# A change to a kernel

A Trainium2 kernel in raw Bass. Each change is traced through the code before it is run; then its result is given, and at the end why.

## The inputs

The reference program's inputs, by name, type and shape:

~~~text
L0_attn_u: float32 [8, 512, 128]
L0_attn_W_in: float32 [1064, 128]
L0_attn_conv_w: float32 [288, 1, 4]
L0_attn_conv_b: float32 [288]
L0_attn_dt_bias: float32 [8]
L0_attn_A_log: float32 [8]
L0_attn_D_param: float32 [8]
L0_attn_ln_gamma: float32 [256]
L0_attn_ln_beta: float32 [256]
L0_attn_W_gate: float32 [256, 256]
L0_attn_b_gate: float32 [256]
L0_attn_W_out: float32 [128, 512]
L0_ffn_shared_up: float32 [2, 64, 128]
L0_ffn_shared_down: float32 [2, 128, 64]
L0_ffn_routed_up: float32 [16, 64, 128]
L0_ffn_routed_down: float32 [16, 128, 64]
L0_ffn_router_w: float32 [16, 128]
L1_attn_Wq: float32 [128, 128]
L1_attn_bq: float32 [128]
L1_attn_Wk: float32 [128, 128]
L1_attn_bk: float32 [128]
L1_attn_Wv: float32 [128, 128]
L1_attn_bv: float32 [128]
L1_attn_Wo: float32 [128, 128]
L1_attn_bo: float32 [128]
L1_attn_g1: float32 [128]
L1_attn_b1: float32 [128]
L1_attn_W1: float32 [128, 512]
L1_attn_c1: float32 [512]
L1_attn_W2: float32 [512, 128]
L1_attn_c2: float32 [128]
L1_attn_g2: float32 [128]
L1_attn_b2: float32 [128]
L1_ffn_gate_w: float32 [8, 128]
L1_ffn_gate_b: float32 [8]
L1_ffn_w1: float32 [8, 512, 128]
L1_ffn_b1: float32 [8, 512]
L1_ffn_w2: float32 [8, 128, 512]
L1_ffn_b2: float32 [8, 128]
~~~

## The kernel

This version passes the check below. Parts that the changes do not touch are left out, as marked.

~~~python
from contextlib import ExitStack
import numpy as np
import concourse.bass as bass
from concourse import mybir
F32 = mybir.dt.float32
BF16 = mybir.dt.bfloat16
ALU = mybir.AluOpType
ACT = mybir.ActivationFunctionType
AXX = mybir.AxisListType.X
P = 128
BATCH, SEQ = 8, 512
TILES = SEQ // P
NT = BATCH * TILES
EPS = 1e-5
HEADS, HDIM, NSTATE, INNER, TAPS = 8, 32, 16, 256, 4
# ... lines 16 to 19 left out
GROUPS = 4
KEYS = 3 * WIN
FFN = 512
EXP1, EDIM1 = 8, 512
# ... lines 24 to 31 left out
    at, out = 0, {}
    for name, width in layout:
# ... lines 34 to 36 left out
def wait(eng, sem, value):
    if isinstance(value, int) and value <= 0:
        return
    eng.wait_ge(sem, value)
# ... lines 41 to 44 left out
def over_sequences(eng, body):
    body(0)
    with eng.Fori(1, BATCH) as n:
        body(n)
class Core:
    def __init__(self, nc, ctx):
        self.nc, self.ctx = nc, ctx
    def sb(self, name, shape, dt=F32):
        t = self.ctx.enter_context(self.nc.sbuf_tensor(name, shape, dt))
        return t
    def sem(self, name):
        return self.ctx.enter_context(self.nc.semaphore(name))
def norm_phase(nc, core, tag, x, x_loaded, w_small, n_small, n_exp, bias_row, logits, top8, xn_tokens):
    with ExitStack() as ctx:
        sb = lambda name, shape, dt=F32: ctx.enter_context(nc.sbuf_tensor(tag + name, shape, dt))
        sem = lambda name: ctx.enter_context(nc.semaphore(tag + name))
# ... lines 61 to 123 left out
            def _(pool):
                def sequence(n):
                    pool.wait_ge(mv_done, TILES * n + TILES)
                    wait(pool, xn_done, TILES * n)
                    nc.gpsimd.tensor_tensor(var_eps[:, :], mean_var[:, :, 1], core.eps[:, 0:TILES], ALU.add).then_inc(vareps_done, 1)
                    pool.wait_ge(vareps_done, n + 1)
                    nc.gpsimd.tensor_tensor(rstd[:, :], var_eps[:, :], core.minus_half[:, 0:TILES], ALU.pow).then_inc(rstd_done, 1)
                pool.wait_ge(core.params_in, core.params_count)
                over_sequences(pool, sequence)
# ... lines 133 to 154 left out
            def _(act):
                def sequence(n):
                    for c in range(TILES):
                        t = n * TILES + c
                        act.wait_ge(turned, t + 1)
                        wait(act, small_mm, t - TILES + 1)
                        nc.scalar.activation(xnT_tile[:, c, :], ps_turn[c % 2][:, 0:P], ACT.Copy).then_inc(xnT_done, 1)
                        nc.scalar.activation(core.xnT[:, bass.ds(t * P, P)], ps_turn[c % 2][:, 0:P], ACT.Copy).then_inc(xnT_done, 1)
                        if xn_tokens is not None:
                            nc.scalar.activation(xn_tokens[:, bass.ds(t * P, P)], xn[:, c, :], ACT.Copy).then_inc(xnT_done, 1)
                over_sequences(act, sequence)
def routing0_phase(nc, core, logits, top8, dt_bias, a_log):
    with ExitStack() as ctx:
        sb = lambda name, shape, dt=F32: ctx.enter_context(nc.sbuf_tensor("r0_" + name, shape, dt))
        sem = lambda name: ctx.enter_context(nc.semaphore("r0_" + name))
# ... lines 170 to 237 left out
            def _(act):
                act.wait_ge(dve_step, 1)
                nc.scalar.activation(one_plus[:, :, :], pre[:, :, :], ACT.Abs).then_inc(abs_done, 1)
                act.wait_ge(abs_done, 1)
                nc.scalar.activation(small_exp[:, :, :], one_plus[:, :, :], ACT.Exp, scale=-1.0).then_inc(act_ready, 1)
                nc.scalar.activation(a_exp[:, :], a_log, ACT.Exp).then_inc(act_ready, 1)
                act.wait_ge(dve_step, 2)
                nc.scalar.activation(shifted[:, :, :], shifted[:, :, :], ACT.Exp).then_inc(act_ready, 1)
                act.wait_ge(dve_step, 10)
                nc.scalar.activation(log_1p[:, :, :], one_plus[:, :, :], ACT.Ln).then_inc(act_ready, 1)
                act.wait_ge(sums_copied, 2)
                nc.scalar.activation(core.exp_cum[:, :, :], core.cum[:, :, :], ACT.Exp).then_inc(act_ready, 1)
                nc.scalar.activation(flat(core.exp_total), core.bank[1][:, 0:NT * HEADS], ACT.Exp).then_inc(act_ready, 1)
                nc.scalar.activation(core.w_end[:, :, :], core.w_end[:, :, :], ACT.Exp).then_inc(act_ready, 1)
            @block.tensor
            def _(pe):
                pe.wait_ge(decay_ready, 1)
                nc.tensor.matmul(core.bank[0][:, 0:NT * HEADS], core.upper[:, :], flat(decay), start=True, stop=True).then_inc(sums_ready, 1)
                nc.tensor.matmul(core.bank[1][:, 0:NT * HEADS], core.ones[:, :], flat(decay), start=True, stop=True).then_inc(sums_ready, 1)
def experts0_phase(nc, core, w_up, w_down):
    with ExitStack() as ctx:
        sb = lambda name, shape, dt=F32: ctx.enter_context(nc.sbuf_tensor("m0_" + name, shape, dt))
        sem = lambda name: ctx.enter_context(nc.semaphore("m0_" + name))
# ... lines 261 to 263 left out
        up_done, gelu_done, gates_in, spread_done, gated_done, down_done, added = (
# ... lines 265 to 270 left out
        with nc.Block() as block:
# ... lines 272 to 308 left out
            def _(act):
                def sequence(n):
                    for m in range(UPS):
                        act.wait_ge(up_done, n * UPS + m + 1)
                        if m == 0:
                            wait(act, down_done, (n - 1) * UPS + 1)
                            out = gated[:, 0, :]
                        else:
                            wait(act, gated_done, n * ROUTED + m - 2)
                            out = hidden[:, (m - 1) % 2, :]
                        nc.scalar.activation(out, ps_up[m % 3][:, :], ACT.Gelu).then_inc(gelu_done, 1)
                over_sequences(act, sequence)
            @block.gpsimd
            def _(pool):
                def sequence(n):
                    for m in range(1, UPS):
                        wait(pool, spread_done, n * ROUTED + m - 2)
                        nc.gpsimd.tensor_copy(
                            gates[:, (m - 1) % 2, :, :].rearrange("p c (e u) -> p c e u", e=2),
                            core.gates0[:, bass.ds(n * TILES, TILES), 2 * (m - 1):2 * m].unsqueeze(3).to_broadcast(
                                [P, TILES, 2, EDIM0])).then_inc(gates_in, 1)
                over_sequences(pool, sequence)
            @block.vector
            def _(dve):
                def add(n):
                    dve.wait_ge(down_done, (n + 1) * UPS)
                    here = core.x[:, bass.ds(n * SEQ, SEQ)]
# ... lines 336 to 347 left out
def skip_phase(nc, core, w_zx, w_out):
    with ExitStack() as ctx:
        sb = lambda name, shape, dt=F32: ctx.enter_context(nc.sbuf_tensor("sk_" + name, shape, dt))
        sem = lambda name: ctx.enter_context(nc.semaphore("sk_" + name))
        silu = sb("silu", [P, 2, SEQ])
        skip = sb("skip", [P, 2, SEQ])
        in_done, silu_done, skip_done, out_done, added = (
# ... lines 355 to 357 left out
        with nc.Block() as block:
# ... lines 359 to 382 left out
            def _(act):
                def sequence(n):
                    for k in range(2):
                        act.wait_ge(in_done, 4 * n + 2 * k + 1)
                        wait(act, skip_done, 2 * (n - 1) + k + 1)
                        nc.scalar.activation(silu[:, k, :], ps_in[2 * k][:, :], ACT.Silu).then_inc(silu_done, 1)
                over_sequences(act, sequence)
            @block.vector
            def _(dve):
                def add(n):
                    dve.wait_ge(out_done, n + 1)
                    here = core.x[:, bass.ds(n * SEQ, SEQ)]
                    nc.vector.tensor_tensor(here, ps_out[:, :], here, ALU.add).then_inc(added, 1)
                def sequence(n):
                    wait(dve, out_done, n)
# ... lines 398 to 405 left out
def conv_phase(nc, core, w_xbc, conv_w, conv_b):
    with ExitStack() as ctx:
        sb = lambda name, shape, dt=F32: ctx.enter_context(nc.sbuf_tensor("cv_" + name, shape, dt))
        sem = lambda name: ctx.enter_context(nc.semaphore("cv_" + name))
# ... lines 410 to 415 left out
        pads_zero, in_done, first_tap, taps_done, silu_done, turned, kept = (
            sem("pads_zero"), sem("in_done"), sem("first_tap"), sem("taps_done"), sem("silu_done"), sem("turned"), sem("kept"))
        ps_in = core.bank[0:3]
        ps_turn = core.bank[3:5]
        with nc.Block() as block:
            @block.tensor
            def _(pe):
                def project(n):
                    for m in range(3):
                        wait(pe, first_tap, 3 * (n - 1) + m + 1)
                        nc.tensor.matmul(ps_in[m][:, :], w_xbc[:, m * P:(m + 1) * P],
                                         core.xnT[:, bass.ds(n * SEQ, SEQ)], start=True, stop=True).then_inc(in_done, 1)
# ... lines 428 to 488 left out
def ssm_phase(nc, core, w_gate, w_out, gamma, beta, b_gate, d_param):
    with ExitStack() as ctx:
        sb = lambda name, shape, dt=F32: ctx.enter_context(nc.sbuf_tensor("ss_" + name, shape, dt))
        sem = lambda name: ctx.enter_context(nc.semaphore("ss_" + name))
# ... lines 493 to 516 left out
        s = type("Sems", (), {k: sem(k) for k in names.split()})
# ... lines 518 to 521 left out
        HALF = HEADS // 2
# ... lines 523 to 525 left out
        with nc.Block() as block:
            @block.gpsimd
            def _(pool):
                def prepare(n, c):
# ... lines 530 to 538 left out
                    wait(pool, s.y_done, t - 1)
# ... lines 540 to 557 left out
                def steps(n):
                    for c in range(TILES):
                        if live(n, c, 0):
                            prepare(n, c)
                        if live(n, c, 2):
                            root(*back(n, c, 2))
# ... lines 564 to 566 left out
            def _(pe):
# ... lines 568 to 603 left out
                def gate(n):
                    pe.wait_ge(s.yT_done, 2 * TILES * (n + 1))
                    pe.wait_ge(s.added, n + 1)
# ... lines 607 to 611 left out
                def out(n):
# ... lines 613 to 618 left out
                    last.then_inc(s.out_done, 1)
                def steps(n):
                    for c in range(TILES):
                        if live(n, c, 0):
                            chunk(n, c)
                        ready = c == TILES - 1 and live(n, 0, 1)
                        if ready:
                            gate(n - 1)
                        if live(n, c, 1):
                            outputs(*back(n, c, 1))
                        if ready:
                            out(n - 1)
                        if live(n, c, 3):
                            turn(*back(n, c, 3))
                pe.sem_inc(s.out_done, 1)
# ... lines 634 to 637 left out
            def _(act):
                def exponentials(n, c):
                    t = tile(n, c)
                    for half in range(2):
                        act.wait_ge(s.diff_done, 2 * t + half + 1)
                        here = mix[:, half * HALF:(half + 1) * HALF, :]
                        nc.scalar.activation(here, here, ACT.Exp).then_inc(s.exp_done, 1)
# ... lines 645 to 652 left out
                def squash(n):
                    act.wait_ge(s.out_done, n + 1)
# ... lines 655 to 658 left out
                def steps(n):
                    for c in range(TILES):
                        if live(n, c, 0):
                            exponentials(n, c)
                        if c == TILES - 1 and live(n, 0, 1):
                            squash(n - 1)
                        if live(n, c, 3):
                            keep(*back(n, c, 3))
# ... lines 667 to 670 left out
            def _(dve):
                dve.sem_inc(s.added, 1)
                nc.vector.tensor_scalar(half_bias[:, :], b_gate, 0.5, None, ALU.mult).then_inc(s.halves_ready, 1)
                nc.vector.tensor_scalar(half_out[:, :], w_out[:, 2 * P:4 * P], 0.5, None, ALU.mult).then_inc(s.halves_ready, 1)
                def differences(n, c):
                    t = tile(n, c)
                    for half in range(2):
                        wait(dve, s.weights_done, 2 * (t - 1) + half + 1)
                        dve.wait_ge(s.spread_done, 2 * t + half + 1)
                        here = core.cum[:, bass.ds(t, 1), half * HALF:(half + 1) * HALF].rearrange("p o h -> p (o h)")
                        nc.vector.tensor_tensor(mix[:, half * HALF:(half + 1) * HALF, :],
                                                ps_spread[half][:, :].rearrange("p (h t) -> p h t", h=HALF),
                                                here.unsqueeze(2).to_broadcast([P, HALF, P]), ALU.subtract).then_inc(s.diff_done, 1)
# ... lines 684 to 686 left out
                def update_state(n, c):
# ... lines 688 to 694 left out
                    nc.vector.tensor_tensor(new.rearrange("p (h d) -> p h d", h=HEADS), old.rearrange("p (h d) -> p h d", h=HEADS),
                                            fade.unsqueeze(2).to_broadcast([NSTATE, HEADS, HDIM]), ALU.mult).then_inc(s.scaled_done, 1)
                    dve.wait_ge(s.scaled_done, 2 * n + c)
                    nc.vector.tensor_tensor(new, ps_state[0:NSTATE, 0:INNER], new, ALU.add).then_inc(s.state_done, 1)
                def finish(n, c):
                    t = tile(n, c)
                    b = c % 2
                    here = y[:, b, :]
# ... lines 703 to 705 left out
                    if c:
                        fade = core.exp_cum[:, bass.ds(t, 1), :].rearrange("p o h -> p (o h)")
                        nc.vector.tensor_tensor(here.rearrange("p (h d) -> p h d", h=HEADS),
                                                ps_y[:, INNER:2 * INNER].rearrange("p (h d) -> p h d", h=HEADS),
                                                fade.unsqueeze(2).to_broadcast([P, HEADS, HDIM]), ALU.mult).then_inc(s.inter_done, 1)
                        dve.wait_ge(s.inter_done, 6 * n + 2 * c - 1)
                        nc.vector.tensor_tensor(here, here, x_d[:, b, :], ALU.add).then_inc(s.inter_done, 1)
                        dve.wait_ge(s.inter_done, 6 * n + 2 * c)
                        nc.vector.tensor_tensor(here, ps_y[:, 0:INNER], here, ALU.add).then_inc(s.y_free, 1)
                    else:
                        nc.vector.tensor_tensor(here, ps_y[:, 0:INNER], x_d[:, b, :], ALU.add).then_inc(s.y_free, 1)
                    dve.wait_ge(s.y_free, t + 1)
                    nc.vector.bn_stats(stats[:, b, :], here).then_inc(s.y_done, 1)
                    dve.wait_ge(s.y_done, t + 1)
# ... lines 720 to 743 left out
                def add(n):
                    dve.wait_ge(s.out_done, n + 2)
                    here = core.x[:, bass.ds(n * SEQ, SEQ)]
                    nc.vector.tensor_tensor(here, ps_out[:, :], here, ALU.add).then_inc(s.added, 1)
# ... lines 748 to 767 left out
def attention_phase(nc, core, wq, wk, wv, bq, bk, bv, head_mask, same_head, one_hot, key_mask):
    with ExitStack() as ctx:
        sb = lambda name, shape, dt=F32: ctx.enter_context(nc.sbuf_tensor("at_" + name, shape, dt))
        sem = lambda name: ctx.enter_context(nc.semaphore("at_" + name))
        STEPS = TILES * GROUPS
        BT = P // WIN
        RING = 4
# ... lines 775 to 788 left out
        s = type("Sems", (), {k: sem(k) for k in names.split()})
# ... lines 790 to 810 left out
        with nc.Block() as block:
            @block.gpsimd
            def _(pool):
                half = q_spread[:, 2:4, :, :, :]
                nc.gpsimd.memset(half.rearrange("p g b h q -> p (g b h q)"), 0.0).then_inc(s.cleared, 1)
                def repeat_tokens(n, j):
                    t = TILES * n + j
                    wait(pool, s.v_mm, t - TILES + 1 if isinstance(n, int) else TILES * (n - 1) + j + 1)
                    wait(pool, s.q_done, GROUPS * (t - 1))
                    nc.gpsimd.tensor_copy(x_rep[:, j * BT:(j + 1) * BT, :, :],
                                          core.xnT[:, bass.ds(t * P, P)].rearrange("p (b q) -> p b q", q=WIN)
                                          .unsqueeze(2).to_broadcast([P, BT, GROUPS, WIN])).then_inc(s.x_ready, 1)
                def spread_queries(n, j):
                    pool.wait_ge(s.q_rows_done, TILES * n + j + 1)
                    wait(pool, s.score_mm, STEPS * n + GROUPS * (j - 3))
                    pool.wait_ge(s.x_ready, min(TILES * n + j + 2, NT) if isinstance(n, int) else TILES * n + j + 2)
                    for g in range(GROUPS):
                        rows = slice(WIN * g, WIN * g + WIN)
                        all_heads = [WIN, BT, GROUPS, WIN]
                        wait(pool, s.q_done, GROUPS * (TILES * n + j) + g)
                        nc.gpsimd.tensor_tensor(
# ... lines 832 to 837 stand in the diff
                            repeat_tokens(n, j)
# ... lines 839 to 846 stand in the diff
                sp.dma_start(kT[:, :, :].rearrange("p g k -> p (g k)"), key_mask).then_inc(s.keys_in, 16)
            @block.tensor
            def _(pe):
                def keys_queries(n, j):
                    t = TILES * n + j
# ... lines 852 to 862 left out
                def scores(n, u):
# ... lines 864 to 866 left out
                    if g == 0:
                        pe.wait_ge(s.q_done, GROUPS * (TILES * n + j + 1))
# ... lines 869 to 896 left out
                def steps(n):
                    for u in range(STEPS):
                        if tile := tile_due(n, u, 0):
                            keys_queries(*tile)
                        if tile := tile_due(n, u, VALUES):
                            values(*tile)
                        if step := step_due(n, u, SCORES):
                            scores(*step)
                        if step := step_due(n, u, WEIGH):
                            weigh_values(*step)
# ... lines 907 to 910 left out
            def _(act):
                def keys_queries(n, j):
                    t = TILES * n + j
                    act.wait_ge(s.kq_mm, t + 1)
                    wait(act, s.score_mm, STEPS * n + GROUPS * (j - 2))
# ... lines 916 to 919 left out
                    wait(act, s.q_done, GROUPS * (t - 1))
                    nc.scalar.activation(q_rows[:, j % 2, :], ps_kq[:, P:2 * P], ACT.Identity, bias=bq).then_inc(s.q_rows_done, 1)
                def exponential(n, u):
                    act.wait_ge(s.diff_done, n * STEPS + u + 1)
                    here = probs[:, u % RING, :]
                    nc.scalar.activation(here, here, ACT.Exp).then_inc(s.exp_done, 1)
                def pack(n, j):
                    t = TILES * n + j
                    act.wait_ge(s.pv_mm, GROUPS * (t + 1))
# ... lines 929 to 936 left out
                def final(n, j):
                    t = TILES * n + j
                    act.wait_ge(s.attended_done, t + 2)
                    nc.scalar.activation(core.xnT[:, bass.ds(t * P, P)], attended[:, j % 2, :], ACT.Identity, bias=bv).then_inc(s.final_done, 1)
                def steps(n):
                    for u in range(STEPS):
                        if tile := tile_due(n, u, 0):
                            keys_queries(*tile)
                        if step := step_due(n, u, SCORES):
                            exponential(*step)
                        if tile := tile_due(n, u, PACK):
                            pack(*tile)
                        if tile := tile_due(n, u, FINAL):
                            final(*tile)
                act.sem_inc(s.final_done, 1)
                act.wait_ge(s.keys_in, 16)
                act.wait_ge(s.cleared, 2)
# ... lines 954 to 958 left out
            def _(dve):
                dve.wait_ge(core.params1_in, core.params1_count)
                nc.vector.memset(q_spread[:, 0:2, :, :, :].rearrange("p g b h q -> p (g b h q)"), 0.0).then_inc(s.cleared, 1)
                dve.wait_ge(s.cleared, 2)
# ... lines 963 to 966 left out
                nc.vector.tensor_copy(v_ones[:, :, WIN:], heads.to_broadcast([P, BLOCKS * GROUPS, WIN])).then_inc(s.set_up, 1)
                def values(n, j):
                    t = TILES * n + j
                    dve.wait_ge(s.v_mm, t + 1)
                    wait(dve, s.pv_mm, STEPS * n + GROUPS * (j - 2))
                    nc.vector.tensor_tensor(v_ones[:, j * STEPS:(j + 1) * STEPS, 0:WIN], ps_v[:, :].rearrange("k (a d) -> k a d", d=WIN),
                                            heads.to_broadcast([P, STEPS, WIN]), ALU.mult).then_inc(s.v_done, 1)
# ... lines 974 to 1000 left out
                def steps(n):
                    for u in range(STEPS):
                        if tile := tile_due(n, u, VALUES_OUT):
                            values(*tile)
                        if step := step_due(n, u, SCORES):
                            maximum(*step)
                        if step := step_due(n, u, TURN):
                            turn(*step)
                        if step := step_due(n, u, SCORES):
                            differences(*step)
                        if tile := tile_due(n, u, DIVIDE):
                            divide(*tile)
                over_sequences(dve, steps)
                steps(BATCH)
def mlp_phase(nc, core, wo, w_f1, w_f2, c1, bo, g1, b1, c2, g2, b2):
    with ExitStack() as ctx:
        sb = lambda name, shape, dt=F32: ctx.enter_context(nc.sbuf_tensor("ml_" + name, shape, dt))
        sem = lambda name: ctx.enter_context(nc.semaphore("ml_" + name))
# ... lines 1019 to 1032 left out
        s = type("Sems", (), {k: sem(k) for k in names.split()})
        raw_done, stats_done, mv_done, vareps_done, rstd_done, norm_done = (
            [sem(f"{k}{i}") for i in range(2)] for k in ("raw_done", "stats_done", "mv_done", "vareps_done", "rstd_done", "norm_done"))
# ... lines 1036 to 1039 left out
        here = lambda t, n: t[:, bass.ds(n * SEQ, SEQ)].rearrange("p (c d) -> p c d", c=TILES)
        with nc.Block() as block:
            @block.gpsimd
            def _(pool):
                def inputs(n):
                    wait(pool, s.wo_mm, n)
                    nc.gpsimd.tensor_copy(aT[:, :], core.xnT[:, bass.ds(n * SEQ, SEQ)]).then_inc(s.a_ready, 1)
                    wait(pool, raw_done[0], n)
                    nc.gpsimd.tensor_copy(base[:, :, :], here(core.xn2, n)).then_inc(s.base_part, 1)
# ... lines 1049 to 1072 left out
                def steps(n):
                    if live(n, 0, 0):
                        inputs(n)
                        root(n, 0)
                        scale_h(n)
                    if live(n, 0, 1):
                        root(n - 1, 1)
                        finish(n - 1)
# ... lines 1081 to 1109 left out
                def steps(n):
                    if live(n, 0, 0):
                        project(n)
                    if live(n, 0, 1):
                        mlp(n - 1)
# ... lines 1115 to 1117 left out
            def _(act):
                def steps(n):
                    act.wait_ge(s.turned, n + 1)
                    nc.scalar.activation(hT[:, :], ps_turn[:, :], ACT.Copy).then_inc(s.hT_done, 1)
                    wait(act, s.f2_mm, n)
                    for m in range(HID):
                        act.wait_ge(s.f1_mm, HID * n + m + 1)
                        nc.scalar.activation(hidden[:, m, :], ps_f1[m % 2][:, :], ACT.Gelu_apprx_tanh,
                                             bias=c1[:, m:m + 1]).then_inc(s.gelu_done, 1)
                over_sequences(act, steps)
            @block.vector
            def _(dve):
# ... lines 1130 to 1150 left out
                def second(n):
# ... lines 1152 to 1158 left out
                    nc.vector.tensor_tensor(here(core.x, n), here(core.x, n), raw[1][:, :, :], ALU.add).then_inc(s.added, 1)
                    dve.wait_ge(s.added, n + 1)
                def steps(n):
                    if live(n, 0, 0):
                        first(n)
                    if live(n, 0, 1):
# ... lines 1165 to 1171 stand in the diff
        at_w1, n_w1 = columns(W1)
        at_c1, n_c1 = columns(C1)
        at_r1, n_r1 = columns(R1)
        w1 = lsb("w1", [P, n_w1])
        c1 = lsb("c1", [P, n_c1 + GROUPS + 2 * WIN])
        r1 = lsb("r1", [P, n_r1])
        core.xn2 = lsb("xn2", [P, NT * P])
        logits = lsb("logits1", [P, NT, EXP1])
        top8 = lsb("top1", [P, NT, 8])
        core.params1_in, core.params1_count = lsem("params1_in"), 48
        W = lambda name: w1[:, at_w1[name][0]:at_w1[name][1]]
        C = lambda name: c1[:, at_c1[name][0]:at_c1[name][1]]
        R = lambda name: r1[:, at_r1[name][0]:at_r1[name][1]]
        with nc.Block() as block:
            @block.sync
            def _(sp):
                sp.dma_start(w1[:, :], ins["w1"]).then_inc(core.params1_in, 16)
# ... lines 1189 to 1200 stand in the diff
    key_mask = np.zeros((GROUPS, WIN, GROUPS, BLOCKS + 2, WIN), np.float32)
    for g in range(GROUPS):
        for which, r in enumerate([r for r in range(GROUPS) if r != g]):
            for blk in range(which, BLOCKS, 3):
                key_mask[r, :, g, blk] = np.where((key >= query) & (blk > 0), 0.0, -1e30)
                key_mask[r, :, g, blk + 2] = np.where((key <= query) & (blk < BLOCKS - 1), 0.0, -1e30)
    head_mask = ((channel[:, None] // AHD) % GROUPS == np.arange(GROUPS)) / np.sqrt(AHD)
# ... lines 1208 to 1221 left out
SLOTS = NT + EXP1 - 1
HID1 = EDIM1 // P
RING = 3
def places_phase(nc, core, logits, top8):
    with ExitStack() as ctx:
        sb = lambda name, shape, dt=F32: ctx.enter_context(nc.sbuf_tensor("pl_" + name, shape, dt))
        sem = lambda name: ctx.enter_context(nc.semaphore("pl_" + name))
# ... lines 1229 to 1232 left out
        before = sb("before", [P, EXP1, NT])
        over = sb("over", [P, EXP1, NT])
        tiles_of = sb("tiles_of", [P, EXP1])
        tiles_to = sb("tiles_to", [P, EXP1])
        start = sb("start", [P, EXP1])
        passed = sb("passed", [P, SLOTS, EXP1])
        slot_e = sb("slot_e", [P, SLOTS])
        place = sb("place", [P, NT])
        dve_step, chosen_done, counted = sem("dve_step"), sem("chosen_done"), sem("counted")
        flat = lambda t: t[:, :, :].rearrange("p a b -> p (a b)")
# ... lines 1243 to 1248 stand in the diff
            @block.vector
            def _(dve):
                count = [0]
                def step(ins):
                    count[0] += 1
# ... lines 1254 to 1259 stand in the diff
                nc.vector.scalar_tensor_tensor(flat(chosen), flat(order), 1.0, flat(chosen), ALU.is_le, ALU.mult).then_inc(chosen_done, 1)
                dve.wait_ge(counted, 2)
                step(nc.vector.tensor_copy(counts[:, :, :], core.bank[1][:, 0:NT * EXP1].rearrange("p (t e) -> p e t", e=EXP1)))
                scan(flat(before), core.restart32, flat(counts))
                step(tt(over[:, :, :], before[:, :, NT - 1:NT].to_broadcast([P, EXP1, NT]),
                        core.multiples.unsqueeze(1).to_broadcast([P, EXP1, NT]), ALU.is_gt))
                step(nc.vector.tensor_reduce(tiles_of[:, :], over[:, :, :], AXX, ALU.add))
                step(tt(before[:, :, :], before[:, :, :], counts[:, :, :], ALU.subtract))
                scan(tiles_to[:, :], core.ones[:, 0:EXP1], tiles_of[:, :])
                step(tt(start[:, :], tiles_to[:, :], tiles_of[:, :], ALU.subtract))
                step(nc.vector.tensor_scalar(start[:, :], start[:, :], float(P), None, ALU.mult))
                step(tt(before[:, :, :], before[:, :, :], start[:, :].unsqueeze(2).to_broadcast([P, EXP1, NT]), ALU.add))
                step(tt(order[:, :, :], core.bank[0][:, 0:NT * EXP1].rearrange("p (t e) -> p t e", e=EXP1),
                        before[:, :, :].rearrange("p e t -> p t e"), ALU.add))
                step(tt(order[:, :, :], order[:, :, :], chosen[:, :, :], ALU.mult))
                step(nc.vector.tensor_reduce(place[:, :], order[:, :, :], AXX, ALU.add))
                step(nc.vector.tensor_copy(core.place[:, :], place[:, :]))
                step(tt(passed[:, :, :], core.slot_numbers.unsqueeze(2).to_broadcast([P, SLOTS, EXP1]),
                        tiles_to[:, :].unsqueeze(1).to_broadcast([P, SLOTS, EXP1]), ALU.is_ge))
# ... lines 1279 to 1296 stand in the diff
        sem = lambda name: ctx.enter_context(nc.semaphore("e1_" + name))
        x = sb("x", [P, RING, P])
        xT = sb("xT", [P, RING, P])
        up = sb("up", [P, RING, EDIM1])
        hT = sb("hT", [P, RING, EDIM1])
        y = sb("y", [P, RING, P])
        names = "x_turned xT_done up_mm up_done up_turned hT_done down_mm y_done"
        s = type("Sems", (), {k: sem(k) for k in names.split()})
        x_in = [sem(f"x_in{u}") for u in range(RING)]
        y_out = [sem(f"y_out{u}") for u in range(RING)]
        ps_x, ps_up, ps_h, ps_y = core.bank[0], core.bank[1:4], core.bank[4:7], core.bank[7]
        ROUNDS = SLOTS // RING
        expert_of = lambda eng, slot: eng.value_load(core.slot_expert[0:1, bass.ds(slot, 1)], min_val=0, max_val=EXP1 - 1)
        def going(r, u, lag):
            return not isinstance(r, int) or 0 <= r * RING + u - lag < SLOTS
        def rounds(eng, body):
            body(0)
            body(1)
            with eng.Fori(2, ROUNDS) as r:
                body(r)
# ... lines 1317 to 1336 stand in the diff
                    slot = r * RING + u
                    pe.wait_ge(x_in[u], 16 * (r + 1))
                    wait(pe, s.xT_done, slot)
                    nc.tensor.transpose(ps_x[:, 0:P], x[:, u, :], core.ident).then_inc(s.x_turned, 1)
                def widen(r, u):
                    slot = r * RING + u
                    e = expert_of(pe, slot)
                    pe.wait_ge(s.xT_done, slot + 1)
                    wait(pe, s.up_done, slot - RING + 1)
                    nc.tensor.matmul(ps_up[u][:, :], xT[:, u, :], w_up[:, bass.ds(e * EDIM1, EDIM1)], start=True, stop=True).then_inc(s.up_mm, 1)
                def turn_up(r, u):
                    slot = r * RING + u
                    pe.wait_ge(s.up_done, slot + 1)
                    wait(pe, s.hT_done, slot - RING + 1)
# ... lines 1351 to 1353 left out
                def narrow(r, u):
                    slot = r * RING + u
                    e = expert_of(pe, slot)
                    pe.wait_ge(s.hT_done, slot + 1)
                    if not isinstance(slot, int) or slot:
                        pe.wait_ge(s.y_done, slot + 1)
                    for k in range(HID1):
                        last = nc.tensor.matmul(ps_y[:, 0:P], hT[:, u, k * P:(k + 1) * P], w_down[:, bass.ds((e * HID1 + k) * P, P)],
                                                start=(k == 0), stop=(k == HID1 - 1))
                    last.then_inc(s.down_mm, 1)
                def steps(r):
                    for u in range(RING):
# ... lines 1366 to 1371 stand in the diff
            def _(act):
                def steps(r):
                    for u in range(RING):
                        if going(r, u, 0):
                            slot = r * RING + u
                            act.wait_ge(s.x_turned, slot + 1)
                            wait(act, s.up_mm, slot - RING + 1)
                            nc.scalar.activation(xT[:, u, :], ps_x[:, 0:P], ACT.Copy).then_inc(s.xT_done, 1)
                        if going(r, u, 2):
                            q, v = r + (u - 2) // RING, (u - 2) % RING
                            slot = q * RING + v
                            act.wait_ge(s.up_turned, slot + 1)
                            wait(act, s.down_mm, slot - RING + 1)
                            nc.scalar.activation(hT[:, v, :], ps_h[v][:, :], ACT.Relu).then_inc(s.hT_done, 1)
                rounds(act, steps)
                steps(ROUNDS)
# ... lines 1388 to 1393 stand in the diff
                    dve.wait_ge(s.up_mm, slot + 1)
                    wait(dve, s.up_turned, slot - RING + 1)
                    nc.vector.tensor_tensor(up[:, u, :], ps_up[u][:, :], b_up[:, bass.ds(e * EDIM1, EDIM1)], ALU.add).then_inc(s.up_done, 1)
                def bias_down(r, u):
                    slot = r * RING + u
                    e = expert_of(dve, slot)
                    dve.wait_ge(s.down_mm, slot + 1)
                    if not isinstance(r, int) or r:
                        wait(dve, y_out[u], 16 * r)
                    nc.vector.tensor_tensor(y[:, u, :], ps_y[:, 0:P], b_down[:, bass.ds(e * P, P)], ALU.add).then_inc(s.y_done, 1)
                def steps(r):
                    for u in range(RING):
                        if going(r, u, 1):
                            bias_up(r + (u - 1) // RING, (u - 1) % RING)
                        if going(r, u, 3):
# ... lines 1409 to 1468 stand in the diff
    multiples = np.zeros(width)
    multiples[:NT] = np.arange(NT) * P
    return {
        "more_consts": np.concatenate([np.triu(np.ones((P, P)), 1), row(np.arange(width) % EXP1 != 0, width),
                                       row(np.arange(width) % NT != 0, width), row(multiples, width), row(np.arange(SLOTS), SLOTS)],
                                      1).astype(np.float32),
        "w_up1": a["L1_ffn_w1"].transpose(2, 0, 1).reshape(P, -1),
        "w_down1": a["L1_ffn_w2"].transpose(0, 2, 1).reshape(EXP1 * HID1, P, P).transpose(1, 0, 2).reshape(P, -1),
        "b_up1": a["L1_ffn_b1"].reshape(-1),
# ... lines 1478 to 1480 left out
def build(nc, ins, out, last_phase=99):
    with ExitStack() as ctx:
        core = Core(nc, ctx)
        sb, sem = core.sb, core.sem
        core.banks = ctx.enter_context(nc.psum_tensor("banks", [P, 8, 512], F32))
        core.bank = [core.banks[:, i, :] for i in range(8)]
        core.x = sb("x", [P, NT * P])
        core.xnT = sb("xnT", [P, NT * P])
# ... lines 1489 to 1492 left out
        c0 = sb("c0", [P, n_c0])
        r0 = sb("r0", [P, n_r0])
        consts = sb("consts", [P, 4 * P])
        core.ident, core.upper, core.ones = consts[:, 0:P], consts[:, P:2 * P], consts[:, 2 * P:3 * P]
        core.minus_half, core.eps = consts[:, 3 * P:3 * P + 64], consts[:, 3 * P + 64:4 * P]
# ... lines 1498 to 1504 stand in the diff
        R = lambda name: r0[:, at_r0[name][0]:at_r0[name][1]]
        x_rows = ins["x"].rearrange("b (c p) d -> p (b c) d", p=P)
        out_rows = out.rearrange("b (c p) d -> p (b c) d", p=P)
        def load_x(sp, n):
            sp.dma_start(core.x[:, n * SEQ:(n + 1) * SEQ].rearrange("p (c d) -> p c d", d=P),
                         x_rows[:, n * TILES:(n + 1) * TILES, :]).then_inc(x_in[min(n, 1)], 16)
        with nc.Block() as block:
            @block.sync
            def _(sp):
                load_x(sp, 0)
                sp.dma_start(consts[:, :], ins["consts"]).then_inc(core.params_in, 16)
                sp.dma_start(core.restart[:, :], ins["restart"]).then_inc(core.params_in, 16)
                sp.dma_start(c0[:, :], ins["c0"]).then_inc(core.params_in, 16)
                sp.dma_start(r0[:, :], ins["r0"].partition_broadcast(P)).then_inc(core.params_in, 16)
                sp.dma_start(w0[:, :], ins["w0"]).then_inc(core.params_in, 16)
                for n in range(1, BATCH):
                    load_x(sp, n)
        with ExitStack() as layer:
            lsb = lambda name, shape, dt=F32: layer.enter_context(nc.sbuf_tensor(name, shape, dt))
# ... lines 1524 to 1529 left out
            with ExitStack() as routing:
                logits = routing.enter_context(nc.sbuf_tensor("logits0", [P, NT, EXP0 + HEADS], F32))
                top8 = routing.enter_context(nc.sbuf_tensor("top0", [P, NT, 8], F32))
                norm_phase(nc, core, "n0_", core.x, x_in, W("w_small0"), EXP0 + HEADS, EXP0, None, logits, top8, None)
                routing0_phase(nc, core, logits, top8, R("dt_bias"), R("a_log"))
            if last_phase >= 1:
                experts0_phase(nc, core, W("w_up0"), W("w_down0"))
            if last_phase >= 2:
                skip_phase(nc, core, W("w_zx"), W("w_out"))
            if last_phase >= 3:
                core.x_tokens = lsb("x_tokens", [P, NT, INNER + NSTATE])
                core.b_rows = lsb("b_rows", [NSTATE, 2, NT * P])
# ... lines 1542 to 1548 stand in the diff
                for n in range(BATCH):
                    sp.dma_start(out_rows[:, n * TILES:(n + 1) * TILES, :],
                                 core.x[:, n * SEQ:(n + 1) * SEQ].rearrange("p (c d) -> p c d", d=P)).then_inc(out_done, 16)
                sp.wait_ge(out_done, 16 * BATCH)
def kernel(**inputs):
    import concourse.bacc as bacc
    from concourse.bass_utils import run_bass_kernel_spmd
    a = {k: np.asarray(v) for k, v in inputs.items()}
    def pack(layout, parts):
        cols, width = columns(layout)
# ... lines 1559 to 1593 left out
    ins = {k[3:]: nc.dram_tensor(k, v.shape, mybir.dt.from_np(v.dtype), kind="ExternalInput").ap() for k, v in arrays.items()}
# ... lines 1595 to 1598 left out
~~~

## The check

Each version is built for the chip and then run in the instruction-level simulator with its race detector on. The run must end, and the outputs must be finite and agree with the reference within bounds. A version can fail by a data race, a semaphore race, a deadlock, NaN or inf, wrong values, a read of memory that it has not written, or a refusal by the build. The simulator fills memory that was never written with NaN and refuses most reads of bytes that still belong to an earlier tile.

## Change 1, to the kernel above

~~~diff
--- before.py
+++ after.py
@@ -832,6 +832,8 @@
                             q_spread[rows, g, j * BT:(j + 1) * BT, :, :],
                             q_rows[rows, j % 2, :].rearrange("p (b q) -> p b q", q=WIN).unsqueeze(2).to_broadcast(all_heads),
                             head_mask[rows, :].unsqueeze(1).unsqueeze(3).to_broadcast(all_heads), ALU.mult).then_inc(s.q_done, 1)
+                SENDING = 4
+                A_TILE = NT // (SENDING * TILES)
                 def steps(n):
                     for j in range(TILES):
                         if live(n, j, 0):
@@ -839,8 +841,19 @@
                         if live(n, j, 1):
                             if isinstance(n, int) and n == 0 and j == 1:
                                 pool.wait_ge(s.set_up, 5)
+                            if isinstance(n, int):
+                                pool.wait_ge(core.scattered, 16 * A_TILE * (n * TILES + j))
                             spread_queries(*back(n, j, 1))
-                over_sequences(pool, steps)
+                        if isinstance(n, int) and n < SENDING:
+                            if n == 0 and j == 0:
+                                pool.wait_ge(core.cleared, 16)
+                            for i in range(A_TILE):
+                                scatter_tile(nc, core, (n * TILES + j) * A_TILE + i)
+                for n in range(SENDING):
+                    steps(n)
+                pool.wait_ge(core.scattered, 16 * NT)
+                with pool.Fori(SENDING, BATCH) as n:
+                    steps(n)
                 spread_queries(BATCH - 1, TILES - 1)
             @block.sync
             def _(sp):
@@ -1165,7 +1178,7 @@
                         second(n - 1)
                 over_sequences(dve, steps)
                 steps(BATCH)
-def layer1(nc, core, ins, last_phase):
+def layer1(nc, core, ins, out_rows):
     with ExitStack() as layer:
         lsb = lambda name, shape, dt=F32: layer.enter_context(nc.sbuf_tensor(name, shape, dt))
         lsem = lambda name: layer.enter_context(nc.semaphore(name))
@@ -1189,12 +1202,15 @@
                 sp.dma_start(c1[:, :], ins["c1"]).then_inc(core.params1_in, 16)
                 sp.dma_start(r1[:, :], ins["r1"].partition_broadcast(P)).then_inc(core.params1_in, 16)
                 sp.wait_ge(core.params1_in, 48)
+        routing1(nc, core, ins, layer, logits, top8)
         norm_phase(nc, core, "n1_", core.x, None, W("w_small1"), EXP1, EXP1, R("gate_b"), logits, top8, core.xn2)
+        places_phase(nc, core, logits, top8)
         attention_phase(nc, core, W("wq"), W("wk"), W("wv"), C("bq"), C("bk"), C("bv"), c1[:, n_c1:n_c1 + GROUPS],
                         c1[:, n_c1 + GROUPS:n_c1 + GROUPS + WIN], c1[:, n_c1 + GROUPS + WIN:], ins["key_mask"])
+        experts1_load(nc, core, ins, layer)
         mlp_phase(nc, core, W("wo"), W("w_f1"), W("w_f2"), C("c1"), R("bo"), R("g1"), R("b1"), R("c2"), R("g2"), R("b2"))
-        if last_phase >= 6:
-            experts1(nc, core, ins, layer, logits, top8)
+        experts1_phase(nc, core, core.sorted_x, core.sorted_y, *core.expert_weights)
+        gather_phase(nc, core, out_rows)
 def layer1_arrays(a, pack, slices):
     channel = np.arange(P)
     query, key = np.arange(WIN)[:, None], np.arange(WIN)[None, :]
@@ -1243,6 +1259,7 @@
         with nc.Block() as block:
             @block.tensor
             def _(pe):
+                pe.wait_ge(core.more_in, 16)
                 pe.wait_ge(chosen_done, 1)
                 nc.tensor.matmul(core.bank[0][:, 0:NT * EXP1], core.strict, flat(chosen), start=True, stop=True).then_inc(counted, 1)
                 nc.tensor.matmul(core.bank[1][:, 0:NT * EXP1], core.ones, flat(chosen), start=True, stop=True).then_inc(counted, 1)
@@ -1254,6 +1271,7 @@
                     ins.then_inc(dve_step, 1)
                     dve.wait_ge(dve_step, count[0])
                 tt = nc.vector.tensor_tensor
+                dve.wait_ge(core.more_in, 16)
                 scan = lambda out, keep, data: step(nc.vector.tensor_tensor_scan(out, keep, data, 0.0, ALU.mult, ALU.add))
                 step(tt(chosen[:, :, :], logits[:, :, :], top8[:, :, 0:1].to_broadcast(E), ALU.is_equal))
                 scan(flat(order), core.restart8, flat(chosen))
@@ -1279,18 +1297,6 @@
                 step(nc.vector.tensor_reduce(slot_e[:, :], passed[:, :, :], AXX, ALU.add))
                 step(nc.vector.tensor_scalar(slot_e[:, :], slot_e[:, :], float(EXP1 - 1), None, ALU.min))
                 step(nc.vector.tensor_copy(core.slot_expert[:, :], slot_e[:, :]))
-def scatter_phase(nc, core, sorted_x):
-    with ExitStack() as ctx:
-        scattered = ctx.enter_context(nc.semaphore("scattered"))
-        with nc.Block() as block:
-            @block.gpsimd
-            def _(pool):
-                pool.wait_ge(core.cleared, 16)
-                for t in range(NT):
-                    nc.gpsimd.indirect_dma_start(
-                        out=sorted_x, out_offset=bass.IndirectOffsetOnAxis(ap=core.place[:, t:t + 1], axis=0),
-                        in_=core.xn2[:, t * P:(t + 1) * P], in_offset=None).then_inc(scattered, 16)
-                pool.wait_ge(scattered, 16 * NT)
 def experts1_phase(nc, core, sorted_x, sorted_y, w_up, w_down, b_up, b_down):
     with ExitStack() as ctx:
         sb = lambda name, shape, dt=F32: ctx.enter_context(nc.sbuf_tensor("e1_" + name, shape, dt))
@@ -1317,20 +1323,24 @@
         with nc.Block() as block:
             @block.sync
             def _(sp):
+                sp.wait_ge(core.scattered, 16 * NT)
                 def steps(r):
                     for u in range(RING):
                         if going(r, u, 0):
                             slot = r * RING + u
                             wait(sp, s.x_turned, slot - RING + 1)
                             sp.dma_start(x[:, u, :], sorted_x[bass.ds(slot * P, P), :]).then_inc(x_in[u], 16)
-                        if going(r, u, RING):
-                            slot = (r - 1) * RING + u
-                            sp.wait_ge(s.y_done, slot + 2)
-                            sp.dma_start(sorted_y[bass.ds(slot * P, P), :], y[:, u, :]).then_inc(y_out[u], 16)
                 rounds(sp, steps)
-                steps(ROUNDS)
+            @block.gpsimd
+            def _(pool):
+                def steps(r):
+                    for u in range(RING):
+                        slot = r * RING + u
+                        pool.wait_ge(s.y_done, slot + 2)
+                        pool.dma_start(sorted_y[bass.ds(slot * P, P), :], y[:, u, :]).then_inc(y_out[u], 16)
+                rounds(pool, steps)
                 for u in range(RING):
-                    sp.wait_ge(y_out[u], 16 * ROUNDS)
+                    pool.wait_ge(y_out[u], 16 * ROUNDS)
             @block.tensor
             def _(pe):
                 def turn(r, u):
@@ -1366,6 +1376,7 @@
                         for lag, what in ((0, turn), (1, widen), (2, turn_up), (3, narrow)):
                             if going(r, u, lag):
                                 what(r + (u - lag) // RING, (u - lag) % RING)
+                pe.wait_ge(core.experts_in, 16 * 4)
                 rounds(pe, steps)
                 steps(ROUNDS)
             @block.scalar
@@ -1388,6 +1399,7 @@
             @block.vector
             def _(dve):
                 dve.sem_inc(s.y_done, 1)
+                dve.wait_ge(core.experts_in, 16 * 4)
                 def bias_up(r, u):
                     slot = r * RING + u
                     e = expert_of(dve, slot)
@@ -1409,60 +1421,72 @@
                             bias_down(r - 1, u)
                 rounds(dve, steps)
                 steps(ROUNDS)
-def gather_phase(nc, core, sorted_y):
+def gather_phase(nc, core, out_rows):
     with ExitStack() as ctx:
         gathered = [ctx.enter_context(nc.semaphore(f"gathered{n}")) for n in range(BATCH)]
+        added, out_done = ctx.enter_context(nc.semaphore("added")), ctx.enter_context(nc.semaphore("out_done"))
         with nc.Block() as block:
             @block.gpsimd
             def _(pool):
                 for t in range(NT):
                     nc.gpsimd.indirect_dma_start(
-                        out=core.xn2[:, t * P:(t + 1) * P], out_offset=None, in_=sorted_y,
+                        out=core.xn2[:, t * P:(t + 1) * P], out_offset=None, in_=core.sorted_y,
                         in_offset=bass.IndirectOffsetOnAxis(ap=core.place[:, t:t + 1], axis=0)).then_inc(gathered[t // TILES], 16)
             @block.vector
             def _(dve):
                 for n in range(BATCH):
                     here = slice(n * SEQ, (n + 1) * SEQ)
                     dve.wait_ge(gathered[n], 16 * TILES)
-                    nc.vector.tensor_tensor(core.x[:, here], core.x[:, here], core.xn2[:, here], ALU.add)
-def experts1(nc, core, ins, layer, logits, top8):
+                    nc.vector.tensor_tensor(core.x[:, here], core.x[:, here], core.xn2[:, here], ALU.add).then_inc(added, 1)
+            @block.sync
+            def _(sp):
+                for n in range(BATCH):
+                    sp.wait_ge(added, n + 1)
+                    sp.dma_start(out_rows[:, n * TILES:(n + 1) * TILES, :],
+                                 core.x[:, n * SEQ:(n + 1) * SEQ].rearrange("p (c d) -> p c d", d=P)).then_inc(out_done, 16)
+                sp.wait_ge(out_done, 16 * BATCH)
+def routing1(nc, core, ins, layer, logits, top8):
     lsb = lambda name, shape, dt=F32: layer.enter_context(nc.sbuf_tensor(name, shape, dt))
-    w_up = lsb("w_up1", [P, EXP1 * EDIM1])
-    w_down = lsb("w_down1", [P, EXP1 * EDIM1])
-    b_up = lsb("b_up1", [P, EXP1 * EDIM1])
-    b_down = lsb("b_down1", [P, EXP1 * P])
     more = lsb("more_consts", [P, P + 3 * NT * EXP1 + SLOTS])
     zeros = lsb("zeros", [P, P])
     core.place = lsb("place", [P, NT], mybir.dt.uint32)
     core.slot_expert = lsb("slot_expert", [P, SLOTS], mybir.dt.int32)
-    loaded, zero_set = layer.enter_context(nc.semaphore("experts_in")), layer.enter_context(nc.semaphore("zero_set"))
+    core.more_in, zero_set = layer.enter_context(nc.semaphore("more_in")), layer.enter_context(nc.semaphore("zero_set"))
     core.cleared = layer.enter_context(nc.semaphore("cleared"))
-    sorted_x = nc.dram_tensor("sorted_x", (SLOTS * P, P), F32, kind="Internal").ap()
-    sorted_y = nc.dram_tensor("sorted_y", (SLOTS * P, P), F32, kind="Internal").ap()
+    core.scattered = layer.enter_context(nc.semaphore("scattered"))
+    core.sorted_x = nc.dram_tensor("sorted_x", (SLOTS * P, P), F32, kind="Internal").ap()
+    core.sorted_y = nc.dram_tensor("sorted_y", (SLOTS * P, P), F32, kind="Internal").ap()
     with nc.Block() as block:
         @block.vector
         def _(dve):
             nc.vector.memset(zeros[:, :], 0.0).then_inc(zero_set, 1)
         @block.sync
         def _(sp):
-            sp.dma_start(more[:, :], ins["more_consts"]).then_inc(loaded, 16)
+            sp.dma_start(more[:, :], ins["more_consts"]).then_inc(core.more_in, 16)
             sp.wait_ge(zero_set, 1)
-            sp.dma_start(sorted_x.rearrange("(s p) d -> p s d", p=P), zeros[:, :].unsqueeze(1).to_broadcast([P, SLOTS, P])).then_inc(core.cleared, 16)
-            sp.dma_start(w_up[:, :], ins["w_up1"]).then_inc(loaded, 16)
-            sp.dma_start(w_down[:, :], ins["w_down1"]).then_inc(loaded, 16)
-            sp.dma_start(b_up[:, :], ins["b_up1"].partition_broadcast(P)).then_inc(loaded, 16)
-            sp.dma_start(b_down[:, :], ins["b_down1"].partition_broadcast(P)).then_inc(loaded, 16)
-            sp.wait_ge(loaded, 80)
+            sp.dma_start(core.sorted_x.rearrange("(s p) d -> p s d", p=P),
+                         zeros[:, :].unsqueeze(1).to_broadcast([P, SLOTS, P])).then_inc(core.cleared, 16)
     core.strict = more[:, 0:P]
     width = NT * EXP1
     core.restart8 = more[:, P:P + width]
     core.restart32 = more[:, P + width:P + 2 * width]
     core.multiples = more[:, P + 2 * width:P + 2 * width + NT]
     core.slot_numbers = more[:, P + 3 * width:P + 3 * width + SLOTS]
-    places_phase(nc, core, logits, top8)
-    scatter_phase(nc, core, sorted_x)
-    experts1_phase(nc, core, sorted_x, sorted_y, w_up, w_down, b_up, b_down)
-    gather_phase(nc, core, sorted_y)
+def scatter_tile(nc, core, t):
+    nc.gpsimd.indirect_dma_start(
+        out=core.sorted_x, out_offset=bass.IndirectOffsetOnAxis(ap=core.place[:, t:t + 1], axis=0),
+        in_=core.xn2[:, t * P:(t + 1) * P], in_offset=None).then_inc(core.scattered, 16)
+def experts1_load(nc, core, ins, layer):
+    lsb = lambda name, shape, dt=F32: layer.enter_context(nc.sbuf_tensor(name, shape, dt))
+    widths = {"w_up1": EXP1 * EDIM1, "w_down1": EXP1 * EDIM1, "b_up1": EXP1 * EDIM1, "b_down1": EXP1 * P}
+    core.expert_weights = [lsb(name, [P, width]) for name, width in widths.items()]
+    core.experts_in = layer.enter_context(nc.semaphore("experts_in"))
+    with nc.Block() as block:
+        @block.sync
+        def _(sp):
+            for name, to in zip(widths, core.expert_weights):
+                source = ins[name].partition_broadcast(P) if name.startswith("b_") else ins[name]
+                sp.dma_start(to[:, :], source).then_inc(core.experts_in, 16)
 def experts1_arrays(a):
     row = lambda v, n: np.broadcast_to(np.asarray(v, np.float32), (P, n))
     width = NT * EXP1
@@ -1498,7 +1522,7 @@
         core.spare = sb("spare", [P, 1])
         core.restart = sb("restart", [P, NT * EXP0])
         x_in = [sem("x_in_first"), sem("x_in_rest")]
-        core.params_in, out_done = sem("params_in"), sem("out_done")
+        core.params_in, out_done = sem("params_in"), sem("x_out_done")
         core.params_count = 16 * 5
         W = lambda name: w0[:, at_w0[name][0]:at_w0[name][1]]
         C = lambda name: c0[:, at_c0[name][0]:at_c0[name][1]]
@@ -1542,7 +1566,8 @@
                 conv_phase(nc, core, W("w_xbc"), C("conv_w"), C("conv_b"))
                 ssm_phase(nc, core, W("w_gate"), W("w_out"), C("gamma"), C("beta"), C("b_gate"), R("d_param"))
         if last_phase >= 4:
-            layer1(nc, core, ins, last_phase)
+            layer1(nc, core, ins, out_rows)
+            return
         with nc.Block() as block:
             @block.sync
             def _(sp):
~~~

### Trace

1. Hunks in order.
 - Attention gpsimd: `SENDING = 4`, `A_TILE`, waits on `core.scattered` and `core.cleared`, `scatter_tile` calls. Sequences 0 to 3 are unrolled and the rest run in `Fori(SENDING, BATCH)`.
 - `layer1`: new order `routing1`, norm, `places_phase`, attention, `experts1_load`, mlp, `experts1_phase`, `gather_phase`.
 - `places_phase`: PE and DVE wait `core.more_in >= 16`.
 - `scatter_phase` is removed.
 - `experts1_phase`: sync waits `scattered`, the `y` stores move to gpsimd, and PE and DVE wait `experts_in >= 64`.
 - `gather_phase`: `added` and `out_done` are new, and sync stores the output.
 - `routing1`, `scatter_tile`, `experts1_load` replace `experts1`.
 - `build`: semaphore renamed `x_out_done`, early `return`.

2. Scatter counts. NT = 32 and TILES = 4, so A_TILE = 32 // 16 = 2. Tile index is `(n * TILES + j) * A_TILE + i`: n=0, j=0 gives 0, 1; n=2, j=1 gives 18, 19; n=3, j=3 gives 30, 31. All 32 tiles are sent once, and 32 * 16 = 512 equals `16 * NT`.

3. Can `pool.wait_ge(core.scattered, 16 * A_TILE * (n * TILES + j))` ask for more than was issued, or be met by the wrong increments? At n=0, j=1 the value is 32 and two transfers have been issued. At n=1, j=0 it is 128 and eight have been issued. At n=3, j=3 it is 480 against 30 issued. Each wait asks for exactly everything in flight, so no later transfer's partial increments can fill it. The Trainium skill's DMA page warns that transfers sharing a semaphore can satisfy an intermediate count early; here only full totals are awaited, and the next pair is issued after the wait. The last wait, 512, comes before the `Fori`. Neither a hang nor an ambiguous wait follows.

4. Does unrolling alter the older waits? `repeat_tokens` takes the integer form `t - TILES + 1`: at n=2, j=1 that is 9 - 3 = 6, and the symbolic form gives 4 * 1 + 1 + 1 = 6. In `spread_queries(0, 3)`, reached at n=1, j=0, `x_ready` must reach min(5, 32) = 5, and `repeat_tokens(1, 0)`, issued just before on the same queue, is the fifth increment. The condition `n == 0 and j == 1` still fires `set_up` once. With symbolic n, `isinstance(n, int) and n < SENDING` stops at the first test. The definitions of `live` and `back` are left out, though integer and symbolic arguments were both already passed to them. The counts agree.

5. What does a scatter read and write? It reads `core.place[:, t:t + 1]`, written by DVE in `places_phase`, and `core.xn2`, written by norm's `xn_tokens` activation. Both phases are closed Blocks before attention. `place` now exists from `routing1`, before `places_phase` writes it. Attention's printed code writes `core.xnT` in `final`, not `xn2`. The mlp reads `xn2` into `base`; lines 1130 to 1150 are left out, so a write there cannot be excluded from print alone, but the tensor named for that work is `raw`, and the residual result goes to `core.x`. Nothing printed makes early sending change the data.

6. Is zeroing ordered before the scatter? Sync waits `zero_set >= 1`, then the clear increments `core.cleared` by 16. Pool waits `core.cleared, 16` at n=0, j=0 ahead of the first `scatter_tile`. `zeros` lives in the layer stack, so leaving the Block with the transfer in flight does not free its source. The attention semaphore `at_cleared` is another name.

7. `places_phase` reads `core.strict`, `restart8`, `restart32`, `multiples`, `slot_numbers`, all slices of `more`. `more_in` receives one increment of 16. PE waits before the matmul on `core.strict`; DVE waits before its first `scan`. The slice attributes are assigned at the end of `routing1`, ahead of the call. No unguarded consumer is visible.

8. Weights. `experts1_load` issues four transfers on `experts_in`, total 64, and the waits ask for 16 * 4. PE reads `w_up` and `w_down`; DVE reads `b_up` and `b_down`; the activation engine reads neither. The list order matches `w_up, w_down, b_up, b_down` in the unpacking. The buffers are opened in the layer stack after attention's stack closes, so the mlp buffers lie above them. Could the loads overwrite attention bytes still being read? They issue from a new Block after attention's Block, the same boundary by which every phase reuses memory.

9. Space. Attention gains `more`, (128 + 768 + 39) * 4 = 3740 bytes, plus about 0.8 KB. The mlp gains that and 3 * 16 KiB + 4 KiB = 52 KiB. Known residents there are `x`, `xnT` and `xn2` at 16 KiB each and small constants. The widths of `w0` and the mlp buffers are left out, so the total cannot be formed; 100 KiB and some small packs leave ample distance to about 208 KiB.

10. Experts stores on gpsimd. SLOTS = 39 and ROUNDS = 13, with rounds 0, 1 and `Fori(2, 13)`. Slot 0 waits `y_done >= 2`: one from `sem_inc` and one from slot 0's `bias_down`. Slot 38 waits 40, and 1 + 39 = 40 arrives. DVE waits `y_out[u] >= 16 * r` before rewriting `y[:, u, :]`, so one store per semaphore is in flight. The tail waits 16 * 13 for each u, matching thirteen stores. The sync stream loses its stores, and its `steps(ROUNDS)` would have held no load, since slot 39 fails `going`. Loads still wait `x_turned`. A plain fp32 SBUF to DRAM transfer from gpsimd is legal, software generated; a register offset in its DRAM slice is the least demonstrated operand, and the skill states no bar.

11. Are those stores and loads free of a cycle? The store of slot s needs `y_done`, hence `bias_down`, which needs only the store of s - 3. Loads need transposes alone. Separating the queues removes dependencies and adds none. The sync wait for 512 is already met.

12. Gather. Pool has awaited every `y_out` before reading `core.sorted_y`. Writing `xn2` follows all scatter reads, completed at 512. DVE waits 64 per sequence on a separate `gathered[n]`, increments `added`, and sync waits n + 1 before storing that slice of `core.x`. The next addition touches another slice. `out_done` is awaited at 128 for eight stores.

13. Names: `out_done` in gather does not meet the held `x_out_done`; `added` elsewhere carries prefixes. `return` in `build` skips only the old output stores, which gather now does.

14. Weighing. No certain fault appears. The riskiest new accesses are the scatters overlapping attention, closed by `pool.wait_ge(core.cleared, 16)`, the closed `places_phase` Block and the full-count waits. Residual risk lies in unprinted mlp lines touching `xn2`, in space, and in the gpsimd store with a register offset. The forecast is that the version passes.

Verdict before the run: it passes the check (chance of passing: 84 in 100).

### Result

The version failed with a data race.

~~~text
RaceCondition: Serialization hazard (Pool instruction with Q7 core 0 reading SBUF partitions 96-111 then Pool instruction with Q7 core 6 reading SBUF partitions 96-111): the earlier instruction is Pool instruction #398 and engine Pool is only synchronized with Pool instructions through #397 when the current instruction issues; two Q7 cores both reading, or both writing, the same 16 SBUF partitions at the same time can corrupt data and hang the Pool engine (seen on trn2 hardware). Make the Pool engine wait for the earlier instruction's completion before it issues the current one.
Earlier instruction:
I-3349 :  PL TensorTensor wait:S[at_q_done]>=3 out=[dt.float32@at_q_spread_set+792576:[[8192, 32], [1, 512]]] in=[dt.float32@at_q_rows_set+24576:[[256, 32], [32, 4], [0, 4], [1, 32]], dt.float32@c1_set+7207:[[75, 32], [0, 4], [1, 4], [0, 32]]] op=AluOpType.mult  update:S[at_q_done]++1
Current instruction:
I-3352 :  PL DMACopy out=[dt.float32@sorted_x_set:[[128, 4992], [1, 128]]] in=[dt.float32@xn2_set+256:[[4096, 128], [1, 128]], dt.uint32@place_set+2:[[32, 128], [1, 1]], R[Pool_last_index_3350]] queue=qPoolDynamic mode=Copy oob_is_err=True cce_op=AluOpType.bypass single_packet=False ant_dge_precooked=False  update:S[scattered]+=16
~~~

## Trying a fix

The message's earlier instruction is the `g == 3` multiply of `spread_queries(0, 0)`: it waits `at_q_done>=3`, and its `at_q_rows_set` operand starts at partition 96, so Q7 core 0 reads partitions 96-111. The current one is the scatter of tile 2 (`xn2_set+256`, `place_set+2`), sent at n=0, j=1, where core 6 reads those partitions. The added `scatter_tile` call follows `spread_queries` with no wait on that multiply's `q_done`, so Pool is synchronized only through #397. After step (n, j), four multiplies for each of n * TILES + j tiles have been issued. Every scatter pair needs that full count first. Waiting before the `for i` loop covers all sixteen pairs; in the other direction, the `core.scattered` wait already precedes each unrolled `spread_queries`, and 512 precedes the `Fori`.

~~~diff
--- before.py
+++ after.py
@@ -848,4 +848,5 @@
                             if n == 0 and j == 0:
                                 pool.wait_ge(core.cleared, 16)
+                            wait(pool, s.q_done, GROUPS * (n * TILES + j))
                             for i in range(A_TILE):
                                 scatter_tile(nc, core, (n * TILES + j) * A_TILE + i)
~~~

At n=0, j=1 the new wait asks for 4, exactly the multiplies issued; at n=3, j=3 it asks for 60, again all issued. At n=0, j=0 the value is 0 and `wait` skips it. `repeat_tokens` starts at partition 0, so its cores match the scatter's. No new cycle or space arises, since the awaited multiplies are already queued. The remaining risk is a later fault hidden by this one, in the overlapped weight loads or gpsimd stores. Chance of passing: 86 in 100.

The patched version passed the check.

The run confirms the cause: one added wait cleared the message, and no second fault showed in the simulator; the patched version was not run on a chip. The patch cures the fault, since each scatter pair now follows the completion of every multiply issued before it. It gives up only the overlap of a pair with the last multiply. The count of multiplies issued before each pair rests on `live` and `back`, whose definitions are left out. The change otherwise stands, and no other printed place needs the same wait.

## Why change 1 failed

The rule, apart from the drain, comes from the message.

Before the change, the next Pool instruction after every `g == 3` pass but the last two was the copy in `repeat_tokens`, protected by `wait(pool, s.q_done, GROUPS * (t - 1))`. The scatter was inserted ahead of that wait. The message reports corruption and Pool hangs on trn2 hardware, so a chip run could come out wrong or hang; how often is not known.

The trace in hindsight. No step visited the place between the end of `spread_queries` and the scatter. Step 3 tested `pool.wait_ge(core.scattered, 16 * A_TILE * (n * TILES + j))`, which orders earlier scatters before the queries, and never asked about the reverse. Its counts hold. Step 4 recounted the older waits without asking what each protects or whether the new instruction comes ahead of it. Step 5 listed `core.place[:, t:t + 1]` and `core.xn2` but not which Q7 core reads which partitions, so its close, that nothing printed makes early sending change the data, is false: two cores reading the same partitions can corrupt data. Step 14 then called the overlap closed by `core.cleared`, the Block and the full-count waits, none of which covers it.

The print showed it: `rows = slice(WIN * g, WIN * g + WIN)` starts three of four passes off partition 0, the loop waits on `q_done` before every pass but the very first, and the scatter spans all 128 partitions with no such wait. The Trainium skill's GPSIMD page also warns that consecutive Pool instructions are no barrier between cores, stated there for reading what another core wrote.

To carry over. When an instruction is inserted on the Pool queue beside ones that start at another partition, map each side's Q7 cores from its own start partition. Check whether the insertion now comes ahead of the wait that protected the old neighbour.
